# A change to a kernel

A Trainium2 kernel in raw Bass. Each change is traced through the code before it is run; then its result is given, and at the end why.

## The inputs

From the reference program:

~~~python
kernel_name = 'mk_seq_postln_d4_jaxref_r8_20bae8'
~~~

The reference program's inputs, by name, type and shape:

~~~text
L0_attn_x: float32 [4, 512, 128]
L0_attn_Wq: float32 [1024, 128]
L0_attn_Wk: float32 [1024, 128]
L0_attn_Wv: float32 [1024, 128]
L0_attn_Wa: float32 [1024, 128]
L0_attn_ba: float32 [1024]
L0_attn_Wb: float32 [16, 128]
L0_attn_bb: float32 [16]
L0_attn_Wg: float32 [1024, 128]
L0_attn_Wo: float32 [128, 1024]
L0_attn_qcw: float32 [1024, 1, 4]
L0_attn_qcb: float32 [1024]
L0_attn_kcw: float32 [1024, 1, 4]
L0_attn_kcb: float32 [1024]
L0_attn_vcw: float32 [1024, 1, 4]
L0_attn_vcb: float32 [1024]
L0_attn_ln_w: float32 [64]
L0_attn_ln_b: float32 [64]
L0_ffn_w1_w: float32 [512, 128]
L0_ffn_w1_s: float32 [512]
L0_ffn_w2_w: float32 [512, 128]
L0_ffn_w2_s: float32 [512]
L0_ffn_h1_w: float32 [512, 512]
L0_ffn_h1_s: float32 [512]
L0_ffn_h2_w: float32 [512, 512]
L0_ffn_h2_s: float32 [512]
L0_ffn_w3_w: float32 [128, 512]
L0_ffn_w3_s: float32 [128]
L1_attn_Wq: float32 [128, 128]
L1_attn_bq: float32 [128]
L1_attn_Wk: float32 [128, 128]
L1_attn_bk: float32 [128]
L1_attn_Wv: float32 [128, 128]
L1_attn_bv: float32 [128]
L1_attn_Wo: float32 [128, 128]
L1_attn_bo: float32 [128]
L1_attn_Wpk: float32 [128, 128]
L1_attn_bpk: float32 [128]
L1_attn_Wpq: float32 [128, 128]
L1_attn_bpq: float32 [128]
L1_attn_rel_emb: float32 [128, 128]
L1_ffn_t_emb: float32 [4, 128]
L1_ffn_sw1: float32 [128, 256]
L1_ffn_sb1: float32 [256]
L1_ffn_sw3: float32 [128, 256]
L1_ffn_sb3: float32 [256]
L1_ffn_sw2: float32 [256, 128]
L1_ffn_sb2: float32 [128]
L1_ffn_w1: float32 [8, 128, 128]
L1_ffn_b1: float32 [8, 128]
L1_ffn_w2: float32 [8, 128, 128]
L1_ffn_b2: float32 [8, 128]
L2_attn_time_maa_x: float32 [1, 1, 128]
L2_attn_time_maa_w: float32 [1, 1, 128]
L2_attn_time_maa_k: float32 [1, 1, 128]
L2_attn_time_maa_v: float32 [1, 1, 128]
L2_attn_time_maa_r: float32 [1, 1, 128]
L2_attn_time_maa_w1: float32 [128, 128]
L2_attn_time_maa_w2: float32 [4, 32, 128]
L2_attn_time_decay: float32 [1, 1, 128]
L2_attn_time_decay_w1: float32 [128, 64]
L2_attn_time_decay_w2: float32 [64, 128]
L2_attn_time_faaaa: float32 [8, 16]
L2_attn_W_r: float32 [128, 128]
L2_attn_W_k: float32 [128, 128]
L2_attn_W_v: float32 [128, 128]
L2_attn_W_o: float32 [128, 128]
L2_attn_ln_g: float32 [128]
L2_attn_ln_b: float32 [128]
L2_ffn_W: float32 [128, 128]
L2_ffn_b: float32 [128]
L2_ffn_V_r: float32 [128, 32]
L2_ffn_C: float32 [128, 32]
L3_attn_wq: float32 [128, 128]
L3_attn_wk: float32 [128, 128]
L3_attn_wv: float32 [128, 128]
L3_ffn_Ws1: float32 [128, 512]
L3_ffn_bs1: float32 [512]
L3_ffn_Ws2: float32 [256, 128]
L3_ffn_bs2: float32 [128]
L3_ffn_We1: float32 [12, 128, 768]
L3_ffn_be1: float32 [12, 768]
L3_ffn_We2: float32 [12, 384, 128]
L3_ffn_be2: float32 [12, 128]
L3_ffn_Wr: float32 [128, 12]
L3_ffn_br: float32 [12]
~~~

## The kernel

This version passes the check below. Parts that the changes do not touch are left out, as marked.

~~~python
import itertools
from contextlib import ExitStack
import numpy as np
import concourse.bass as bass
from concourse import mybir
F32 = mybir.dt.float32
BF16 = mybir.dt.bfloat16
ALU = mybir.AluOpType
ACT = mybir.ActivationFunctionType
AXX = mybir.AxisListType.X
P = 128
B, T = 4, 512
N = B * T
PAD = 3
TAIL = 64
EPS = 1e-5
class Chip:
    def __init__(self, nc, ctx, dram):
        self.nc, self.ctx, self.dram = nc, ctx, dram
        self.X = self.sb("X", [P, B, PAD + T + TAIL])
        self.R = self.sb("R", [P, B, T])
        self.ones_mean = self.sb("ones_mean", [P, P])
        self.ident = self.sb("ident", [P, P])
        self.eps = self.sb("eps", [P, 1])
# ... lines 25 to 31 stand in the diff
        return self.ctx.enter_context(self.nc.semaphore(name))
    def block(self, ctx):
        return ctx.enter_context(self.nc.Block())
def load_start(c):
    loaded = c.sem("start_loaded")
    zeroed = c.sem("start_zeroed")
    with ExitStack() as ctx:
        block = c.block(ctx)
        @block.sync
        def _(eng):
            eng.wait_ge(zeroed, 1)
            for b in range(B):
                eng.dma_start(c.X[:, b, PAD:PAD + T], c.dram["xT"][:, b, :]).then_inc(loaded, 16)
# ... lines 45 to 47 left out
        def _(eng):
            eng.memset(c.X[:, :, PAD + T:], 0.0)
            eng.memset(c.X[:, :, 0:PAD], 0.0).then_inc(zeroed, 1)
            eng.memset(c.ones_mean[:, :], 1.0 / P)
            eng.memset(c.eps[:, :], EPS)
def layernorm(c, loads):
# ... lines 54 to 60 stand in the diff
        D = c.sb(f"ln_D{base}", [P, B, T], ctx)
        Q = c.sb(f"ln_Q{base}", [P, B, T], ctx)
        block = c.block(ctx)
        @block.sync
# ... lines 65 to 68 left out
        def _(eng):
            def mean_of(b):
                eng.matmul(c.ps[:, b, :], c.ones_mean[:, :], c.R[:, b, :], start=True, stop=True).then_inc(mean, 1)
            def variance(b):
                eng.wait_ge(squared, base + b + 1)
                eng.matmul(c.ps[:, 4 + b, :], c.ones_mean[:, :], Q[:, b, :], start=True, stop=True).then_inc(var, 1)
            mean_of(0)
            mean_of(1)
            mean_of(2)
            variance(0)
# ... lines 79 to 88 stand in the diff
                eng.wait_ge(mean, base + b + 1)
                eng.tensor_tensor(D[:, b, :], c.R[:, b, :], c.ps[:, b, :], ALU.subtract).then_inc(centred, 1)
# ... lines 91 to 96 stand in the diff
        @block.scalar
        def _(eng):
            def square(b):
                eng.wait_ge(centred, base + b + 1)
                eng.activation(Q[:, b, :], D[:, b, :], ACT.Square).then_inc(squared, 1)
            def root(b):
                eng.wait_ge(var, base + b + 1)
                eng.activation(Q[:, b, :], c.ps[:, 4 + b, :], ACT.Ln, bias=c.eps[:, 0:1]).then_inc(log, 1)
                eng.wait_ge(log, base + b + 1)
                eng.activation(Q[:, b, :], Q[:, b, :], ACT.Exp, scale=-0.5).then_inc(rstd, 1)
# ... lines 107 to 111 left out
        if pool_blanks:
# ... lines 113 to 128 left out
def ternary_ffn(c):
# ... lines 130 to 132 left out
    loaded, tiles = c.sem("tf_loaded"), c.sem("tf_tiles")
# ... lines 134 to 150 left out
    SPAN, ROW = 64, 256
    c.bands = [[c.nc.dram_tensor(f"da_bands{i}{j}", (UNITS * P * ROW,), F32, kind="Internal").ap() for j in range(2)] for i in range(2)]
    with ExitStack() as ctx:
# ... lines 154 to 159 left out
        G = c.sb("tf_G", [P, HT, T], ctx)
# ... lines 161 to 163 left out
        pairs = [(w1[:, :], d["tf_w1"]), (w2[:, :], d["tf_w2"]), (s[:, :], d["tf_s"]), (h1[:, :, :], d["tf_h1"]),
                 (h2[:, :, :], d["tf_h2"]), (w3[:, :, :], d["tf_w3"])]
# ... lines 166 to 237 left out
def hashed_ffn(c):
    d = c.dram
    E, HS = 8, 2
# ... lines 241 to 243 left out
    loaded, tiles, outs = c.sem("hf_loaded"), c.sem("hf_tiles"), c.sem("hf_outs")
    silus, gelus, gated = c.sem("hf_silus"), c.sem("hf_gelus"), c.sem("hf_gated")
    prepared, scaled, chain = c.sem("hf_prepared"), c.sem("hf_scaled"), c.sem("hf_chain")
    with ExitStack() as ctx:
# ... lines 248 to 253 left out
        bias = c.sb("hf_bias", [P, 2 * HS + 1 + 2 * E], ctx)
        b_out = c.sb("hf_b_out", [P, 3 * E], ctx)
        G = c.sb("hf_G", [P, B, HS, T], ctx)
# ... lines 257 to 259 left out
        pairs = [(sw1[:, :], d["hf_sw1"]), (sw3[:, :], d["hf_sw3"]), (sw2[:, :, :], d["hf_sw2"]), (w1[:, :, :], d["hf_w1"]),
                 (w2[:, :, :], d["hf_w2"]), (bias[:, :], d["hf_bias"])]
# ... lines 262 to 294 left out
        def _(eng):
            eng.wait_ge(loaded, 16 * len(pairs))
            for b in range(B):
                for m in range(HS):
                    eng.wait_ge(tiles, 4 * b + 2 * m + 1)
                    eng.activation(G[:, b, m, :], c.ps[:, 4 * (b % 2) + 2 * m, :], ACT.Silu,
                                   bias=bias[:, m:m + 1]).then_inc(silus, 1)
            for r in range(E):
                for j, e in enumerate((first[r], second[r])):
                    n = 2 * r + j
                    eng.wait_ge(tiles, 4 * B + n + 1)
                    eng.activation(EH[:, r, j, :], c.ps[:, n % 8, 0:B * C], ACT.Gelu,
                                   bias=bias[:, B1 + e:B1 + e + 1]).then_inc(gelus, 1)
            eng.wait_ge(prepared, 1)
            for r in range(E):
                eng.wait_ge(outs, r + 1)
                eng.activation(O[:, r, :], c.ps[:, r, 0:B * C], ACT.Identity, scale=0.25,
                               bias=b_out[:, 2 * E + r:2 * E + r + 1]).then_inc(scaled, 1)
# ... lines 313 to 335 left out
def lowrank_ffn(c):
    d = c.dram
    RANK = 32
    loaded, merged, weight, tiles = c.sem("lf_loaded"), c.sem("lf_merged"), c.sem("lf_weight"), c.sem("lf_tiles")
    with ExitStack() as ctx:
        W = c.sb("lf_W", [P, P], ctx)
        V = c.sb("lf_V", [RANK, P], ctx)
        C = c.sb("lf_C", [RANK, P], ctx)
        bias = c.sb("lf_b", [P, 1], ctx)
        M = c.sb("lf_M", [P, P], ctx)
        pairs = [(W[:, :], d["lf_W"]), (V[:, :], d["lf_V"]), (C[:, :], d["lf_C"]), (bias[:, :], d["lf_b"])]
# ... lines 347 to 364 left out
def routed_ffn(c):
    d = c.dram
    E, HR, HS = 12, 3, 2
# ... lines 368 to 371 left out
    ROW = P + 2
# ... lines 373 to 379 left out
    with ExitStack() as ctx:
# ... lines 381 to 387 left out
        bias = c.sb("rf_bias", [P, E * 2 * HR + 2 * HS + 1], ctx)
# ... lines 389 to 400 left out
        both = c.sb("rf_both", [P, NT, E], ctx)
# ... lines 402 to 409 left out
        count = c.sb("rf_count", [P, E], ctx)
        ends = c.sb("rf_ends", [P, E], ctx)
# ... lines 412 to 415 left out
        rows = ctx.enter_context(c.nc.sbuf_tensor("rf_rows", [P, 2, NT], U32))
# ... lines 417 to 424 left out
        G = c.sb("rf_G", [P, 2, HR, P], ctx)
        A = c.sb("rf_A", [P, 2, HR, P], ctx)
# ... lines 427 to 432 left out
        pairs = [(Wr[:, :], d["rf_Wr"]), (br[:, :], d["rf_br"]), (order[:, :], d["rf_order"]), (marks[:, :], d["rf_marks"]),
                 (below[:, :], d["rf_below"]), (going_on[:, :], d["rf_going_on"]), (limits[:, :], d["rf_limits"]),
                 (numbers[:, :], d["rf_numbers"]), (experts[:, :], d["rf_experts"]),
                 (be2[:, :], d["rf_be2"]), (bias[:, :], d["rf_bias"]), (Ws1[:, :, :], d["rf_Ws1"]), (Ws2[:, :, :], d["rf_Ws2"])]
# ... lines 437 to 439 left out
        ps = c.ps
# ... lines 441 to 479 left out
        def _(eng):
            def shared_first(b):
                X = c.X[:, b, PAD:PAD + T]
# ... lines 483 to 568 left out
        def _(eng):
# ... lines 570 to 590 left out
            def gelu(j):
# ... lines 592 to 594 left out
                for m in range(HR):
                    ins = eng.activation(G[:, j % 2, m, :], ps[:, 2 + j % 2, m * P:(m + 1) * P], ACT.Gelu, bias=offset[:, j, HR + m:HR + m + 1])
# ... lines 597 to 605 left out
        def _(eng):
            steps = [0]
            def step(ins):
# ... lines 609 to 700 left out
            for j in range(SLOTS):
# ... lines 702 to 705 left out
                for m in range(HR):
                    ins = eng.scalar_tensor_tensor(A[:, j % 2, m, :], ps[:, 4 + j % 2, m * P:(m + 1) * P], offset[:, j, m:m + 1], G[:, j % 2, m, :],
# ... lines 708 to 716 left out
def rwkv_attention(c):
    d = c.dram
    HS = 16
    DEEP = 4
    BEHIND = 3
    loaded, chain = c.sem("rw_loaded"), c.sem("rw_chain")
# ... lines 723 to 725 left out
    with ExitStack() as ctx:
# ... lines 727 to 735 left out
        heads = c.sb("rw_heads", [P, P], ctx)
# ... lines 737 to 747 left out
        S = c.sb("rw_S", [P, DEEP, 1 + T], ctx)
        rS = c.sb("rw_rS", [P, DEEP, T], ctx)
        Y = c.sb("rw_Y", [P, T], ctx)
        centred = c.sb("rw_centred", [P, T], ctx)
        Q = c.sb("rw_Q", [P, 2, T], ctx)
        pairs = [(maa[:, :], d["rw_maa"]), (w1[:, :], d["rw_w1"]), (w2[:, :], d["rw_w2"]), (dw1[:, :], d["rw_dw1"]),
                 (dw2[:, :], d["rw_dw2"]), (Wrkv[:, :, :], d["rw_Wrkv"]), (Wo[:, :], d["rw_Wo"]),
                 (spread[:, :, :], d["rw_spread"]), (gather[:, :, :], d["rw_gather"]), (heads[:, :], d["rw_heads"])]
# ... lines 756 to 764 left out
        def _(eng):
# ... lines 766 to 787 left out
            def keys(b):
                eng.wait_ge(chain, b * STEPS + 8)
                eng.matmul(turn(1), Wrkv[:, 0, :], mix[:, 1, :], start=True, stop=True).then_inc(pe_done, 1)
# ... lines 791 to 1047 left out
HEADS = 16
DH = P // HEADS
QUAD = 4
GROUPS = HEADS // QUAD
QT = T // P
UNITS = QT * QUAD
def rotary_attention(c):
    d = c.dram
    NITER = B * GROUPS
    SIDES, PARTS, ROWS = 2, 3, 64
# ... lines 1058 to 1072 left out
    with ExitStack() as ctx:
# ... lines 1074 to 1077 left out
        F = c.sb("ra_F", [P, SIDES, T], ctx)
# ... lines 1079 to 1084 left out
        V = c.sb("ra_V", [P, 2, QT, GROUPS, P], ctx)
        PT = c.sb("ra_PT", [P, 2, QUAD, T], ctx)
# ... lines 1087 to 1089 left out
        ps = c.ps
# ... lines 1091 to 1103 left out
        c.pool_blanks, c.vector_blanks = rotary_pool_blanks, rotary_vector_blanks
# ... lines 1105 to 1352 left out
                eng.tensor_tensor(F[:, j, :], tmp[:, 2 * j, :], tmp[:, 2 * j + 1, :], ALU.add).then_inc(s["pooled"], 1)
            def rest(b, j):
                eng.wait_ge(s["cast"], 2 * (b * SIDES + j) + 1)
                eng.tensor_tensor(F[:, j, :], F[:, j, :], split[:, j, 0, :], ALU.subtract).then_inc(s["pooled"], 1)
# ... lines 1357 to 1395 left out
                eng.tensor_tensor(F[:, j, :], tmp[:, 2 * j, :], tmp[:, 2 * j + 1, :], ALU.add).then_inc(s["pooled"], 1)
            def first_rest(j):
                eng.wait_ge(s["cast"], 2 * j + 1)
                eng.tensor_tensor(F[:, j, :], F[:, j, :], split[:, j, 0, :], ALU.subtract).then_inc(s["pooled"], 1)
# ... lines 1400 to 1452 left out
def relative_attention(c):
    d, nc = c.dram, c.nc
    SPAN, BAND = 64, 192
    ROW = SPAN + BAND
    WIDE = 3 * SPAN + P
    NITER = B * GROUPS
    TOTAL = NITER * UNITS
    LAST = NITER * QT
    AHEAD, BEHIND, STAGES, RING = 5, 2, 3, 6
    LEAD = AHEAD * QUAD
# ... lines 1463 to 1477 stand in the diff
    PK, PQ = 2, 3
    parts = [nc.dram_tensor(f"da_parts{i}", (SIDES, GROUPS, BLOCKS * QUAD * DH, T), BF16, kind="Internal").ap() for i in range(2)]
    steps = [nc.dram_tensor(f"da_steps{i}", (2 * HEADS, PARTS, T), BF16, kind="Internal").ap() for i in range(2)]
    table_parts = nc.dram_tensor("da_table_parts", (2, BLOCKS, P, BAND), BF16, kind="Internal").ap()
    fixed_parts = nc.dram_tensor("da_fixed_parts", (HEADS, PARTS, BAND), BF16, kind="Internal").ap()
    def skewed(buf, t, half):
        first = (t * QUAD * P + half * 64) * ROW + SPAN
        return bass.AP(buf.tensor, buf.offset + first, [[ROW - 1, 64], [P * ROW, QUAD], [1, BAND]])
    def bf16(name, shape, ctx):
        return ctx.enter_context(nc.sbuf_tensor(name, shape, BF16))
    with ExitStack() as ctx:
        W = c.sb("da_W", [P, 3, P], ctx)
        place = c.sb("da_place", [P, GROUPS, P], ctx)
        bias = c.sb("da_bias", [P, 4], ctx)
        bv = c.sb("da_bv", [P, P], ctx)
        bo = c.sb("da_bo", [P, 1], ctx)
        heads = c.sb("da_heads", [P, HEADS], ctx)
        PT = c.sb("da_PT", [P, 2, QUAD, T], ctx)
        early = PT[:, :, :, :].rearrange("p s h t -> p (s h t)")
        rel = early[:, 0:256].rearrange("p (k x) -> p k x", k=2)
        Wp = early[:, 256:512].rearrange("p (k x) -> p k x", k=2)
        pairs = [(Wp, d["da_Wp"]), (rel, d["da_rel"]), (bias[:, :], d["da_bias"]), (W[:, :, :], d["da_W"]), (heads[:, :], d["da_heads"]),
                 (bv[:, :], d["da_bv"]), (bo[:, :], d["da_bo"]), (place[:, :, :], d["da_place"])]
        AT = bf16("da_AT", [P, HEADS, BAND], ctx)
        Q = bf16("da_Q", [P, 2, GROUPS, QUAD, T], ctx)
        K = bf16("da_K", [P, GROUPS, QUAD, T], ctx)
        QL, QU = Q[:, 0, :, :, :], Q[:, 1, :, :, :]
        packed_ones = 1.0019378662109375
        def operand(tile, first, last):
            return tile[first:last, :, :, :].rearrange("p g h t -> p (g h t)")
        def clear(eng, rows, value):
            eng.memset(rows.bitcast(F32), value).then_inc(s["cleared"], 1)
        def half_ones(eng, half):
            clear(eng, QL[FIXED:P, half * GROUPS // 2:(half + 1) * GROUPS // 2, :, :].rearrange("p g h t -> p (g h t)"), packed_ones)
        def relative_pool_blanks(eng):
# ... lines 1513 to 1527 stand in the diff
        step_split = bf16("da_step_split", [2 * HEADS, PARTS, T], ctx)
        V = c.sb("da_V", [P, 2, QT, P + 24], ctx)
        AB = c.sb("da_AB", [P, STAGES, QUAD, 2, BAND], ctx)
        window = c.sb("da_window", [P, RING * QUAD, P + 2 * SPAN], ctx)
        across = c.sb("da_across", [P, RING * QUAD * WIDE + SPAN], ctx)
        top = c.sb("da_top", [P, UNITS], ctx)
        E = c.sb("da_E", [P, 2, T], ctx)
        total = c.sb("da_total", [P, 2, UNITS], ctx)
        inverse = c.sb("da_inverse", [P, UNITS], ctx)
        wide = c.sb("da_wide", [P, UNITS, 32], ctx)
# ... lines 1538 to 1547 stand in the diff
        PACKS = 4
        BLOCK = QUAD * DH * T
        WRITES = len(REPEATED) + len(CYCLED)
# ... lines 1551 to 1557 stand in the diff
            return m, u, m // GROUPS, m % GROUPS, u // QUAD, u % QUAD
        def score_bank(U):
            return (0, 1, 5)[U % 3]
# ... lines 1561 to 1567 stand in the diff
        def mixing(u):
            if u in (6, 7, 8):
                return 0, {6: (0,), 7: (1,), 8: (2, 3)}[u]
            if u < 5:
# ... lines 1572 to 1575 left out
        def written(m):
# ... lines 1577 to 1583 left out
        def wide_tile(t):
            return wide[:, t * QUAD:(t + 1) * QUAD, :].rearrange("p h c -> p (h c)")
        def copied(eng, U):
            eng.wait_ge(s["probs_s" if U % 2 else "probs_v"], U // 2 + 1)
        @block.sync
        def _(eng):
            def group(m, side):
                buf = parts[m // GROUPS % 2][side, m % GROUPS]
# ... lines 1592 to 1613 stand in the diff
                if m >= GROUPS:
                    eng.wait_ge(s["scores"], UNITS * (m - GROUPS + 1))
                eng.wait_ge(s["written"], written(m))
                for tile, side in ((K, KEYS), (QL, QUERIES)):
                    buf, at = group(m, side)
                    eng.dma_start(tile[0:ROWS, g, :, :].rearrange("p h t -> p (h t)"), bass.AP(buf, at, [[QUAD * T, ROWS], [1, QUAD * T]]))\
                       .then_inc(packed, 16)
                src = steps[b % 2]
                for i, dst in enumerate((QU[ROWS:ROWS + PARTS, g, :, :], K[UPPER:UPPER + PARTS, g, :, :])):
                    some = bass.AP(src.tensor, src.offset + (i * HEADS + g * QUAD) * PARTS * T, [[T, PARTS], [PARTS * T, QUAD], [1, T]])
                    eng.dma_start(dst, some).then_inc(packed, 16)
            def write_tables():
                eng.wait_ge(s["tables"], JUMPED + 4)
                for first, count in CYCLED:
                    eng.dma_start(table_parts[0, first:first + count].rearrange("i p x -> p i x"), table_split[:, 0, 0:count, :])\
                       .then_inc(s["loaded"], 16)
                for part, first, times in REPEATED:
                    eng.dma_start(table_parts[1, first:first + times].rearrange("i p x -> p i x"),
                                  table_split[:, 1, part, :].unsqueeze(1).to_broadcast([P, times, BAND])).then_inc(s["loaded"], 16)
                eng.wait_ge(s["tables"], TABLED)
                eng.dma_start(fixed_parts, fixed_split[:, :, :]).then_inc(s["loaded"], 16)
            def write_bands(j):
                M, t = j // QT, j % QT
                eng.wait_ge(s["ab_copied"], (j + 1) * QUAD)
                for side in range(2):
                    buf = c.bands[M % 2][side]
                    dst = bass.AP(buf.tensor, buf.offset + t * QUAD * P * ROW + (0 if side else SPAN), [[ROW, P], [P * ROW, QUAD], [1, BAND]])
                    eng.dma_start(dst, AB[:, j % STAGES, :, side, :]).then_inc(s[f"wrote{j % STAGES}"], 16)
            def read_windows(j):
# ... lines 1643 to 1650 left out
                units = across[:, 0:RING * QUAD * WIDE].rearrange("p (u x) -> p u x", x=WIDE)[:, :, SPAN:]
                for dst, buf in ((window, c.bands[m % 2][0]), (units, c.bands[m % 2][1])):
                    for half in range(2):
                        eng.dma_start(dst[64 * half:64 * half + 64, first:first + QUAD, SPAN * half:SPAN * half + BAND], skewed(buf, t, half))\
                           .then_inc(s[f"windows{j % 2}"], 16)
# ... lines 1656 to 1661 stand in the diff
            for j in range(AHEAD):
                write_bands(j)
                if j == 0:
                    pack(1)
                elif j <= AHEAD - BEHIND:
# ... lines 1667 to 1687 left out
        def _(eng):
# ... lines 1689 to 1745 left out
            def mix(S, blocks):
                m, t = S // QT, S % QT
                b, g = m // GROUPS, m % GROUPS
                if blocks[0] == 0:
                    if t == 0:
                        eng.wait_ge(s["sided"], SIDED * (b + 1))
                        if m:
                            eng.wait_ge(s["normed"], m)
                    copied(eng, S * QUAD + QUAD - 2)
                    copied(eng, S * QUAD + QUAD - 1)
                for k in blocks:
                    for h in range(QUAD):
                        first = (g * QUAD + h) * DH
                        mm = eng.matmul(ps[32 * h:32 * h + 32, MIX_BANK, t * P:(t + 1) * P], V[:, b % 2, k, first:first + 32],
# ... lines 1760 to 1762 left out
            def invert(m):
                eng.wait_ge(s["wide"], widened(m))
                if m:
                    eng.wait_ge(s["added_up"], m + 1)
                if m % GROUPS == 0 and m // GROUPS + 1 < B:
                    eng.wait_ge(s["sided"], SIDED * (m // GROUPS + 2))
                for t in range(QT):
                    mm = eng.transpose(ps[:, SIDE_BANK, t * P:(t + 1) * P], wide_tile(t), c.ident[:, :])
                mm.then_inc(s["wide_t"], 1)
# ... lines 1772 to 1788 stand in the diff
            score(0)
            score(1)
            for m in range(NITER + 1):
                b, g = m // GROUPS, m % GROUPS
                for u in range(UNITS):
# ... lines 1794 to 1809 left out
                    if g == 0 and b + 1 < B and m < NITER:
                        if u == 11:
                            if m:
                                eng.wait_ge(s["added_up"], m + 1)
                            prepared(b + 1, 0, Wq)
# ... lines 1815 to 1819 left out
                    if g == 1 and b + 1 < B and u == 0:
                        eng.wait_ge(s["cast"], CASTS * (b + 1) + 3)
                        tokens(b + 1)
        @block.scalar
        def _(eng):
            def pack_tables():
                eng.wait_ge(s["loaded"], 16 * (len(pairs) + TABLE_WRITES))
                for g in range(GROUPS):
                    for side, tile in enumerate((AT, BT)):
                        src = table_parts[side]
# ... lines 1830 to 1836 stand in the diff
                              QL[FIXED:FIXED + PARTS, :, :, :].rearrange("p g h t -> p (g h t)")).then_inc(s["loaded"], 16)
            def high(b, j):
                eng.wait_ge(s["sided"], SIDED * b + j + 1)
                if b and j == 0:
                    eng.wait_ge(s["written"], written(GROUPS * b - 1))
                eng.activation(split[:, j, 0, :], F[:, j, :], ACT.Copy).then_inc(s["cast"], 1)
            def keep_steps(b):
                eng.wait_ge(s["projected"], projections(b, 3))
                src = ps[0:2 * HEADS, prepared_bank(b, 2), :]
                if b == 0:
                    eng.wait_ge(s["tables"], JUMPED)
                eng.activation(step, src, ACT.Identity, bias=jump[:, 0:1])
                eng.activation(step_split[:, 0, :], src, ACT.Identity, bias=jump[:, 0:1]).then_inc(s["cast"], 1)
            def middle(b, j, after):
                eng.wait_ge(s["pooled"], POOLED * b + after)
                eng.activation(split[:, j, 1, :], F[:, j, :], ACT.Copy).then_inc(s["cast"], 1)
            def band(v):
# ... lines 1854 to 1857 left out
                eng.activation(AB[:, j % STAGES, h, :, :], ps[:, band_bank(v), 0:2 * BAND].rearrange("p (k x) -> p k x", k=2), ACT.Copy)\
                   .then_inc(s["ab_copied"], 1)
            def exponential(U):
# ... lines 1861 to 1866 left out
                eng.activation(E[:, U % 2, :], ps[:, score_bank(U), :], ACT.Exp, bias=top[:, u:u + 1],
                               accum_out=total[:, m % 2, u:u + 1]).then_inc(s["exps"], 1)
            def copy(U):
# ... lines 1870 to 1873 left out
                eng.activation(PT[:, S % 2, h, :], ps[:, 2 + U % 2, :], ACT.Copy).then_inc(s["probs_s"], 1)
            def keep(m):
                eng.wait_ge(s["wide_t"], m + 1)
# ... lines 1877 to 1889 stand in the diff
            eng.activation(across[:, RING * QUAD * WIDE:], c.X[:, 0, PAD + T:PAD + T + SPAN], ACT.Copy)
            for half in range(2):
# ... lines 1892 to 1898 stand in the diff
                b, g = m // GROUPS, m % GROUPS
                for u in range(UNITS):
                    U = m * UNITS + u
# ... lines 1902 to 1917 left out
        def _(eng):
            def less(b, j, cast):
                eng.wait_ge(s["cast"], CASTS * b + cast)
                eng.tensor_tensor(F[:, j, :], F[:, j, :], split[:, j, 0, :], ALU.subtract).then_inc(s["pooled"], 1)
            def last(b, j, cast):
                eng.wait_ge(s["cast"], CASTS * b + cast)
                eng.tensor_tensor(split[:, j, 2, :], F[:, j, :], split[:, j, 1, :], ALU.subtract).then_inc(s["pooled"], 1)
            def prepare(b):
# ... lines 1926 to 1940 stand in the diff
                eng.tensor_copy(QU[0:ROWS, g, :, :].rearrange("p h t -> p (h t)").bitcast(F32),
                                QL[0:ROWS, g, :, :].rearrange("p h t -> p (h t)").bitcast(F32)).then_inc(s["wide"], 1)
            prepare(0)
# ... lines 1944 to 1946 left out
            for m in range(NITER):
# ... lines 1948 to 1953 left out
                eng.wait_ge(s["inverted"], m + 1)
                if m:
                    eng.wait_ge(s["wide_t"], m)
# ... lines 1957 to 1963 stand in the diff
            def settled():
                eng.wait_ge(s["tables"], count[0])
            def queries(b):
                eng.wait_ge(s["projected"], projections(b, 1))
                if b:
                    eng.wait_ge(s["pooled"], POOLED * b)
                eng.tensor_scalar(F[:, QUERIES, :], ps[:, prepared_bank(b, 0), :], ends[:, 0:1], scale, ALU.add, ALU.mult).then_inc(s["sided"], 1)
            def keys(b):
                eng.wait_ge(s["projected"], projections(b, 2))
                eng.tensor_scalar(F[:, KEYS, :], ps[:, prepared_bank(b, 1), :], bias[:, Wk:Wk + 1], None, ALU.add).then_inc(s["sided"], 1)
            def values(b):
                eng.wait_ge(s["projected"], projections(b, 4))
                if b >= 2:
                    eng.wait_ge(s["mixed"], QT * GROUPS * (b - 1))
                eng.tensor_tensor(V[:, b % 2, :, 0:P], ps[:, prepared_bank(b, 3), :].rearrange("p (k x) -> p k x", k=QT),
                                  bv[:, :].unsqueeze(1).to_broadcast([P, QT, P]), ALU.add).then_inc(s["sided"], 1)
# ... lines 1980 to 2003 left out
            def invert(m):
                eng.wait_ge(s["exps"], (m + 1) * UNITS)
                if m:
                    eng.wait_ge(s["wide"], widened(m - 1))
                eng.reciprocal(inverse[:, :], total[:, m % 2, :]).then_inc(s["inverted"], 1)
            def norm(m):
                eng.wait_ge(s["wide_c"], m + 1)
                eng.wait_ge(s["mixed"], (m + 1) * QT)
                if m:
                    eng.wait_ge(s["placed"], m)
                eng.tensor_tensor(ON[:, :], ps[:, MIX_BANK, :], IT[:, :], ALU.mult).then_inc(s["normed"], 1)
            def add(m):
# ... lines 2016 to 2055 stand in the diff
            eng.memset(window[0:64, :, SPAN + P:], 0.0)
            eng.tensor_scalar(c.R[:, :, :], c.X[:, :, PAD:PAD + T], bo[:, 0:1], None, ALU.add).then_inc(s["added_up"], 1)
            eng.wait_ge(s["added_up"], 1)
            for m in range(NITER + 1):
# ... lines 2060 to 2079 left out
def delta_attention(c):
    d = c.dram
    M = 8
    CP = 32
    NC = T // CP
    CH = 16
    SB = 8
    NP = B * M
    DK = 64
    XC = 2 * CH
    TAPS = PAD + 1
    I = 32
# ... lines 2092 to 2104 left out
    with ExitStack() as ctx:
# ... lines 2106 to 2124 left out
        GX = c.sb("dl_GX", [P, 2, 2 * GR, GR, XC // 2], ctx)
        Gflat = c.sb("dl_G", [P, GC * 4], ctx)
        G = Gflat[:, 0:2 * CP * CP].rearrange("p (x t) -> p x t", t=CP)
# ... lines 2128 to 2130 left out
        F = c.sb("dl_F", [P, 2, I, 2, SB + 1], ctx)
        FB = c.sb("dl_FB", [P, 2, I, 2, SB], ctx)
# ... lines 2133 to 2138 left out
        XP = c.sb("dl_XP", [P, 2, I, SB + 1], ctx)
# ... lines 2140 to 2144 left out
        D = c.sb("dl_D", [P, CP * NP], ctx)
        YX = D[:, 0:CH * I].rearrange("p (x i) -> p x i", i=I)
        Q = c.sb("dl_Q", [P, CP * NP], ctx)
        gate = c.sb("dl_gate", [P, CP, NP], ctx)
        back = D[:, CH * I:CH * I + B * CP].rearrange("p (b t) -> p b t", b=B)
        ends = [c.nc.dram_tensor(f"dl_ends{e}", (2, DK * I), F32, kind="Internal").ap() for e in range(2)]
        BB, LW, LB = 4 * M, 4 * M + 1, 4 * M + 2
        pairs = [(Wb[:, :, :], d["dl_Wb"]), (vec[:, :], d["dl_vec"]), (Wa[:, :], d["dl_Wa"])]
# ... lines 2153 to 2156 left out
        K, QQ, V, A = range(4)
        ORDER = (A, A, V, V, K, K, QQ, QQ)
        AV = 4
        ps = c.ps
# ... lines 2161 to 2396 left out
        def _(eng):
            scale = float(DK) ** -0.5
            def evacuate(m, first, last):
                for i in range(first, last):
                    w, half = ORDER[i], i % 2
                    eng.wait_ge(s["proj"], m * PROJ + i + 1)
                    for r in range(4 * half, 4 * half + 4):
# ... lines 2404 to 2411 left out
                        ins = eng.activation(dst, src, ACT.Sigmoid if w == A else ACT.Silu, bias=vec[:, w * M + r:w * M + r + 1])
                    ins.then_inc(s["evac"], 1)
            def scaled_keys(m):
                eng.wait_ge(s["evac"], m * PROJ + 6)
                for e in range(2):
                    span = slice(e * CH, (e + 1) * CH)
                    eng.activation(kqN[:, :, span, 0], kc[:, e, :, :], ACT.Copy, scale=scale)
                    ins = eng.activation(kkN[:, :, :, span], kc[:, e, :, :].unsqueeze(2).to_broadcast([P, NP, 2, CH]), ACT.Copy, scale=scale)
                ins.then_inc(s["kq"], 1)
            def later_products(m):
                eng.wait_ge(s["g"], 2 * m + 2)
                for n in range(GR):
                    ins = eng.activation(GX[:, :, :, n, :], later_ps[:, :: -1 if n % 2 else 1, :, n, :], ACT.Copy, scale=parity[:, 2 + n:3 + n])
# ... lines 2425 to 2435 left out
            def gates(n):
                eng.wait_ge(s["gate_ps"], n + 1)
                gv = gate[:, :, :].rearrange("p t (b m) -> p m b t", m=M)
                for m in range(M):
                    ins = eng.activation(gv[:, m, :, :], ps[:, 6 + m // 4, (m % 4) * P:(m % 4 + 1) * P].rearrange("p (b t) -> p b t", b=B),
                                         ACT.Sigmoid)
                ins.then_inc(s["gate"], 1)
            def deviation(n):
                eng.preload_act_table_set("natural_log_exp_and_others")
                eng.wait_ge(s["var"], n + 1)
                for k in range(2):
                    ins = eng.activation(Q[:, k * 512:(k + 1) * 512], ps[:, 6 + k, :], ACT.Ln, bias=c.eps[:, 0:1])
# ... lines 2448 to 2473 left out
            def lay_values(m, e):
# ... lines 2475 to 2477 left out
                for t in range(CH):
                    ins = eng.activation(bv[:, e, :, t], values[:, t, :], ACT.Copy, scale=beta_now[:, 0, t:t + 1])
                ins.then_inc(s["laid"], 1)
            def scale_decays(m, e):
# ... lines 2482 to 2484 left out
                for t in range(CH):
                    ins = eng.activation(FB[:, e, :, t // SB, t % SB], F[:, e, :, t // SB, t % SB], ACT.Copy, scale=beta_now[:, 1, t:t + 1])
# ... lines 2487 to 2539 left out
        def _(eng):
            LINKS = 3 * SB - 1
# ... lines 2542 to 2580 left out
            def inputs(j, e, u, at):
                times = slice(u * CH, (u + 1) * CH)
                mine, queries = XP[:, 0, :, 1:][:, :, ::-1], XP[:, 1, :, 0:SB][:, :, ::-1]
# ... lines 2584 to 2623 left out
            def steps(n, e, u):
                base = (4 * n + 2 * e + u) * (LINKS + 1) + 1
                first = u * SB
                mine = Z[:, :, first:first + SB]
                count = [0]
# ... lines 2629 to 2631 left out
                def settled():
                    eng.wait_ge(s["chain"], base + count[0])
                settled()
                link(eng.tensor_tensor(mine[:, :, 0], XP[:, 0, :, SB], aT[:, e, :, u, 2], ALU.mult))
                for t in range(SB):
# ... lines 2637 to 2644 left out
                    x, keys, seen = 2 * (at + t) + 1, slice(at, at + t + 1), mine[:, :, 0:t + 1]
# ... lines 2646 to 2736 left out
        for _ in stage:
# ... lines 2738 to 2750 left out
def laid_out(a):
# ... lines 2752 to 2803 left out
    D = "L1_attn_"
# ... lines 2805 to 2810 left out
    rel = g[D + "rel_emb"].T
    o |= {"da_rel": np.stack([rel, rel[:, ::-1]], axis=1), "da_bo": columns(g[D + "bo"])}
    o["da_place"] = placed_rows(g[D + "Wo"].T)
    D = "L0_attn_"
# ... lines 2815 to 2833 left out
    same = (np.arange(P)[:, None] // 64 == np.arange(P)[None, :] // 64).astype(np.float32)
# ... lines 2835 to 2858 left out
~~~

## The check

Each version is built for the chip and then run in the instruction-level simulator with its race detector on. The run must end, and the outputs must be finite and agree with the reference within bounds. A version can fail by a data race, a semaphore race, a deadlock, NaN or inf, wrong values, a read of memory that it has not written, or a refusal by the build. The simulator fills memory that was never written with NaN and refuses most reads of bytes that still belong to an earlier tile. The race detector takes semaphore waits and drains, with what follows from them, as order. Queue order serves between TensorE's matmuls and transposes, except in the row-tile case below; on another engine it does not order a compute instruction's write after an earlier compute instruction's read, whatever the distance. It also counts as data races, when nothing orders them, two engines on one PSUM bank and 32-partition quadrant, reads included; two matmuls from different row tiles of one tiling mode into one bank and quadrant; and two Pool instructions in which different Q7 cores both read or both write the same 16 partitions, the cores being counted from each operand's start partition. A wait on an engine's compute instruction covers its earlier compute instructions. Most reads of SBUF or PSUM bytes last written under another tensor's name are refused, padding included.

## Change 1, to the kernel above

~~~diff
--- before.py
+++ after.py
@@ -25,7 +25,7 @@
         self.ps = ctx.enter_context(nc.psum_tensor("ps", [P, 8, 512], F32))
         self.norms = 0
         self.past = self.sem("past")
-        self.pool_blanks = self.vector_blanks = None
+        self.pool_blanks = self.vector_blanks = self.tensor_tables = self.vector_tables = None
     def sb(self, name, shape, ctx=None):
         return (ctx or self.ctx).enter_context(self.nc.sbuf_tensor(name, shape, F32))
     def sem(self, name):
@@ -54,7 +54,8 @@
     base = B * c.norms
     c.norms += 1
     pool_blanks, vector_blanks = c.pool_blanks, c.vector_blanks
-    c.pool_blanks = c.vector_blanks = None
+    tensor_tables, vector_tables = c.tensor_tables, c.vector_tables
+    c.pool_blanks = c.vector_blanks = c.tensor_tables = c.vector_tables = None
     mean, centred, squared, var, log, rstd = (c.ln[n] for n in (
         "ln_mean", "ln_centred", "ln_squared", "ln_var", "ln_log", "ln_rstd"))
     with ExitStack() as ctx:
@@ -79,10 +80,14 @@
             mean_of(3)
             for b in range(1, B):
                 variance(b)
-            for b in range(B):
-                eng.wait_ge(centred, base + b + 1)
-                eng.matmul(c.ps[:, b, :], c.ones_mean[:, :], c.R[:, b, :], start=True, stop=True)
-            eng.matmul(c.ps[:, 0, :], c.ones_mean[:, :], c.R[:, 0, :], start=True, stop=True)
+            if tensor_tables:
+                eng.wait_ge(centred, base + B)
+                tensor_tables(eng)
+            else:
+                for b in range(B):
+                    eng.wait_ge(centred, base + b + 1)
+                    eng.matmul(c.ps[:, b, :], c.ones_mean[:, :], c.R[:, b, :], start=True, stop=True)
+                eng.matmul(c.ps[:, 0, :], c.ones_mean[:, :], c.R[:, 0, :], start=True, stop=True)
         @block.vector
         def _(eng):
             for b in range(B):
@@ -91,6 +96,8 @@
             if vector_blanks:
                 vector_blanks(eng)
             for b in range(B):
+                if vector_tables:
+                    vector_tables(eng, b)
                 eng.wait_ge(rstd, base + b + 1)
                 eng.wait_ge(centred, base + b + 1)
                 eng.tensor_tensor(c.X[:, b, PAD:PAD + T], D[:, b, :], Q[:, b, :], ALU.mult)
@@ -1463,15 +1470,15 @@
     PARTS, BLOCKS, ROWS, FIXED, UPPER = 3, 8, 64, 96, 67
     QUERIES, KEYS = range(2)
     SIDES = 2
-    SELECTED = 10
-    JUMPED = SELECTED + 3
+    CHOSEN, SELECTED, JUMPED = 6, 11, 13
     TABLED = JUMPED + 4 + 4
-    CLEARED, BLANKED = 9, 2
+    CLEARED, BLANKED = 8, 2
+    QUERIES_SPLIT, KEYS_SPLIT = 4, 3
     CASTS, POOLED, SIDED, PROJECTED = 5, 7, 3, 4
     TABLE_PRODUCTS = 2
     names = ("loaded", "written", "packed0", "packed1", "wrote0", "wrote1", "wrote2", "windows0", "windows1", "projected", "ab", "cleared",
              "scores", "probs_t", "mixed", "wide_t", "placed", "tables", "sided", "maxima", "probs_v", "inverted",
-             "normed", "added_up", "cast", "ab_copied", "exps", "probs_s", "wide_c", "pooled", "wide", "blanked")
+             "normed", "added_up", "cast", "ab_copied", "exps", "probs_s", "wide_c", "pooled", "wide", "blanked", "emptied")
     s = {n: c.sem("da_" + n) for n in names}
     scale = (DH * 3) ** -0.5
     Wq, Wk, Wv = range(3)
@@ -1513,15 +1520,58 @@
             clear(eng, operand(K, ROWS, FIXED), packed_ones)
             clear(eng, operand(K, FIXED, P), 0.0)
             half_ones(eng, 0)
-        def relative_vector_blanks(eng):
-            clear(eng, operand(QU, ROWS, P), 0.0)
+            eng.wait_ge(s["cleared"], 3)
             clear(eng, AT[ROWS:, :, :].rearrange("p h x -> p (h x)"), 0.0)
-        c.pool_blanks, c.vector_blanks = relative_pool_blanks, relative_vector_blanks
-        yield [(s["loaded"], pairs)]
+            eng.wait_ge(s["cleared"], 4)
+            half_ones(eng, 1)
         ends = c.sb("da_ends", [P, 1], ctx)
         chosen = c.sb("da_chosen", [P, HEADS], ctx)
         raised = c.sb("da_raised", [P, 2, 2, HEADS], ctx)
         jump = c.sb("da_jump", [2 * HEADS, 1], ctx)
+        ps = c.ps
+        pkq = early[:, 512:768].rearrange("p (k x) -> p k x", k=2)
+        tables = early[:, 768:1152].rearrange("p (k x) -> p k x", k=2)
+        fixed = early[0:HEADS, 2048:2240]
+        A_table, B_table = tables[:, 0, :], tables[:, 1, :]
+        count = [0]
+        def relative_tensor_tables(eng):
+            eng.wait_ge(s["loaded"], 16 * len(pairs))
+            eng.matmul(ps[:, 1, 0:P], Wp[:, 0, :], rel[:, 0, :], start=True, stop=True)
+            eng.matmul(ps[:, 1, P:2 * P], Wp[:, 1, :], rel[:, 1, :], start=True, stop=True).then_inc(s["projected"], 1)
+            for _ in range(4):
+                eng.matmul(ps[:, 3, :], c.ones_mean[:, :], c.R[:, 0, :], start=True, stop=True)
+            eng.wait_ge(s["tables"], CHOSEN)
+            eng.matmul(ps[0:HEADS, 2, 0:BAND], chosen[:, :], tables[:, 0, :], start=True, stop=True).then_inc(s["projected"], 1)
+            for _ in range(4):
+                eng.matmul(ps[:, 3, :], c.ones_mean[:, :], c.R[:, 0, :], start=True, stop=True)
+        def relative_vector_tables(eng, b):
+            def table(ins):
+                count[0] += 1
+                ins.then_inc(s["tables"], 1)
+            def settled():
+                eng.wait_ge(s["tables"], count[0])
+            pk, pq = pkq[:, 0, :], pkq[:, 1, :]
+            pk_low, pk_up, pq_low, pq_up = pk[:, 0:1], pk[:, P - 1:P], pq[:, P - 1:P], pq[:, 0:1]
+            if b == 0:
+                table(eng.memset(raised[:, :, :, :], 0.0))
+                table(eng.memset(jump[:, :], 0.0))
+                eng.wait_ge(s["loaded"], 16 * len(pairs))
+                eng.wait_ge(s["projected"], 1)
+                table(eng.tensor_tensor(pkq[:, :, :], ps[:, 1, 0:2 * P].rearrange("p (k x) -> p k x", k=2),
+                                        bias[:, PK:PQ + 1].unsqueeze(2).to_broadcast([P, 2, P]), ALU.add))
+                settled()
+            elif b == 1:
+                table(eng.tensor_scalar(chosen[:, :], heads[:, :], pq_low, -scale, ALU.mult, ALU.mult))
+                table(eng.tensor_scalar(A_table[:, 0:P], pk, pk_low, None, ALU.subtract))
+                table(eng.tensor_scalar(A_table[:, P:], pk_up.to_broadcast([P, BAND - P]), pk_low, None, ALU.subtract))
+                assert count[0] == CHOSEN, count
+                table(eng.tensor_tensor(ends[:, 0:1], bias[:, Wq:Wq + 1], pq_low, ALU.add))
+            elif b == 2:
+                table(eng.tensor_scalar(B_table[:, 0:SPAN + 1], pq_up.to_broadcast([P, SPAN + 1]), pq_low, scale, ALU.subtract, ALU.mult))
+                table(eng.tensor_scalar(B_table[:, SPAN + 1:], pq[:, 0:P - 1], pq_low, scale, ALU.subtract, ALU.mult))
+                settled()
+        c.pool_blanks, c.tensor_tables, c.vector_tables = relative_pool_blanks, relative_tensor_tables, relative_vector_tables
+        yield [(s["loaded"], pairs)]
         BT = bf16("da_BT", [P, HEADS, BAND], ctx)
         F = c.sb("da_F", [P, SIDES, T], ctx)
         split = bf16("da_split", [P, SIDES, PARTS, T], ctx)
@@ -1538,10 +1588,7 @@
         IT = c.sb("da_IT", [P, T], ctx)
         ON = c.sb("da_ON", [P, T], ctx)
         step = IT[0:2 * HEADS, :]
-        pkq = early[:, 512:768].rearrange("p (k x) -> p k x", k=2)
-        tables = early[:, 768:1152].rearrange("p (k x) -> p k x", k=2)
         table_split = early[:, 1152:1728].bitcast(BF16).rearrange("p (k a x) -> p k a x", k=2, a=PARTS)
-        fixed = early[0:HEADS, 2048:2240]
         fixed_split = early[0:HEADS, 2240:2528].bitcast(BF16).rearrange("p (a x) -> p a x", a=PARTS)
         REPEATED = ((0, 0, 3), (1, 3, 3), (2, 6, 2))
         CYCLED = ((0, 3), (3, 3), (6, 2))
@@ -1551,7 +1598,6 @@
         TABLE_WRITES, TABLE_PACKS = len(REPEATED) + len(CYCLED) + 1, 2 * GROUPS + 1
         READY = 16 * (len(pairs) + TABLE_WRITES + TABLE_PACKS + 1)
         MIX_BANK, AB_BANK, SIDE_BANK = 4, 6, 7
-        ps = c.ps
         block = c.block(ctx)
         def where(U):
             m, u = U // UNITS, U % UNITS
@@ -1561,7 +1607,7 @@
         def band_bank(v):
             return MIX_BANK if v < LEAD and v % 2 else AB_BANK
         def projections(b, i):
-            return TABLE_PRODUCTS + PROJECTED * b + i if b else (2, 3, 5, 6)[i - 1]
+            return TABLE_PRODUCTS + PROJECTED * b + i
         def turned(U, first):
             at = slot(U) * WIDE + SPAN + first
             return across[:, at:at + P]
@@ -1592,22 +1638,23 @@
                 return buf.tensor, buf.offset
             def write_queries(m):
                 b, g = m // GROUPS, m % GROUPS
-                eng.wait_ge(s["pooled"], POOLED * (b + 1))
+                eng.wait_ge(s["pooled"], POOLED * b + QUERIES_SPLIT)
                 buf, at = group(m, QUERIES)
                 rows = slice(g * QUAD * DH, (g + 1) * QUAD * DH)
                 for part, first, times in REPEATED:
                     dst = bass.AP(buf, at + first * BLOCK, [[T, QUAD * DH], [BLOCK, times], [1, T]])
                     eng.dma_start(dst, split[rows, QUERIES, part, :].unsqueeze(1).to_broadcast([QUAD * DH, times, T])).then_inc(s["written"], 16)
+                if g == 0:
+                    eng.wait_ge(s["pooled"], POOLED * (b + 1))
+                    eng.dma_start(steps[b % 2], step_split[:, :, :]).then_inc(s["written"], 16)
             def write_keys(m):
                 b, g = m // GROUPS, m % GROUPS
-                eng.wait_ge(s["pooled"], POOLED * b + 6)
+                eng.wait_ge(s["pooled"], POOLED * b + KEYS_SPLIT)
                 buf, at = group(m, KEYS)
                 rows = slice(g * QUAD * DH, (g + 1) * QUAD * DH)
                 for first, count in CYCLED:
                     dst = bass.AP(buf, at + first * BLOCK, [[T, QUAD * DH], [BLOCK, count], [1, T]])
                     eng.dma_start(dst, split[rows, KEYS, 0:count, :]).then_inc(s["written"], 16)
-                if g == 0:
-                    eng.dma_start(steps[b % 2], step_split[:, :, :]).then_inc(s["written"], 16)
             def pack(m):
                 b, g = m // GROUPS, m % GROUPS
                 packed = s[f"packed{m % 2}"]
@@ -1656,6 +1703,7 @@
             write_tables()
             write_keys(0)
             write_queries(0)
+            eng.wait_ge(s["emptied"], 1)
             pack(0)
             write_keys(1)
             write_queries(1)
@@ -1772,17 +1820,13 @@
             def put(m):
                 eng.wait_ge(s["normed"], m + 1)
                 eng.matmul(ps[:, SIDE_BANK, :], place[:, m % GROUPS, :], ON[:, :], start=True, stop=True).then_inc(s["placed"], 1)
-            eng.wait_ge(s["loaded"], 16 * len(pairs))
-            eng.matmul(ps[:, 5, 0:P], Wp[:, 0, :], rel[:, 0, :], start=True, stop=True)
-            eng.matmul(ps[:, 5, P:2 * P], Wp[:, 1, :], rel[:, 1, :], start=True, stop=True).then_inc(s["projected"], 1)
             prepared(0, 0, Wq)
             prepared(0, 1, Wk)
-            eng.wait_ge(s["tables"], SELECTED)
-            eng.matmul(ps[0:HEADS, 6, 0:BAND], chosen[:, :], tables[:, 0, :], start=True, stop=True).then_inc(s["projected"], 1)
             steps_up(0)
             tokens(0)
             eng.wait_ge(s["loaded"], READY)
             eng.wait_ge(s["cleared"], CLEARED)
+            eng.wait_ge(s["emptied"], 1)
             for v in range(LEAD):
                 band(v)
             eng.wait_ge(s["blanked"], BLANKED)
@@ -1830,7 +1874,10 @@
                         src = bass.AP(src.tensor, src.offset + g * QUAD * DH * BAND, [[P * BAND, BLOCKS], [QUAD * BAND, DH], [1, QUAD * BAND]])
                         heads_of = slice(g * QUAD, (g + 1) * QUAD)
                         eng.dma_start(tile[0:ROWS, heads_of, :].rearrange("p h x -> p (h x)"), src).then_inc(s["loaded"], 16)
+                zeros = c.X[ROWS:FIXED, 0, PAD + T:PAD + T + SPAN].unsqueeze(1).to_broadcast([FIXED - ROWS, GROUPS * QUAD * T // (2 * SPAN), SPAN])
+                eng.activation(operand(QL, ROWS, FIXED).bitcast(F32).rearrange("p (k x) -> p k x", x=SPAN), zeros, ACT.Copy).then_inc(s["cleared"], 1)
                 eng.wait_ge(s["cleared"], CLEARED)
+                eng.wait_ge(s["emptied"], 1)
                 src = bass.AP(fixed_parts.tensor, fixed_parts.offset, [[BAND, PARTS], [PARTS * BAND, HEADS], [1, BAND]])
                 eng.dma_start(AT[FIXED:FIXED + PARTS, :, :], src).then_inc(s["loaded"], 16)
                 eng.dma_start(QU[UPPER:UPPER + PARTS, :, :, :].rearrange("p g h t -> p (g h t)"),
@@ -1877,13 +1924,12 @@
                 if m:
                     eng.wait_ge(s["normed"], m)
                 eng.activation(IT[:, :], ps[:, SIDE_BANK, :], ACT.Copy).then_inc(s["wide_c"], 1)
-            zeros = c.X[ROWS:FIXED, 0, PAD + T:PAD + T + SPAN].unsqueeze(1).to_broadcast([FIXED - ROWS, GROUPS * QUAD * T // (2 * SPAN), SPAN])
-            eng.activation(operand(QL, ROWS, FIXED).bitcast(F32).rearrange("p (k x) -> p k x", x=SPAN), zeros, ACT.Copy).then_inc(s["cleared"], 1)
             for j in range(SIDES):
                 high(0, j)
             keep_steps(0)
             middle(0, KEYS, 1)
             middle(0, QUERIES, 2)
+            pack_tables()
             blank = c.X[:, 0, PAD + T:PAD + T + SPAN].unsqueeze(1).to_broadcast([P, RING * QUAD, SPAN])
             units = across[:, 0:RING * QUAD * WIDE].rearrange("p (u x) -> p u x", x=WIDE)
             eng.activation(units[:, :, 0:SPAN], blank, ACT.Copy)
@@ -1892,7 +1938,6 @@
                 corner = units[64 - 64 * half:128 - 64 * half, :, SPAN + (P + SPAN) * half:2 * SPAN + (P + SPAN) * half]
                 eng.activation(corner, blank[64 - 64 * half:128 - 64 * half, :, :], ACT.Copy)\
                    .then_inc(s["blanked"], 1)
-            pack_tables()
             for v in range(LEAD):
                 band(v)
             for m in range(NITER + 1):
@@ -1926,15 +1971,15 @@
                 eng.wait_ge(s["projected"], projections(b, 3))
                 less(b, KEYS, 2)
                 less(b, QUERIES, 2)
-                eng.wait_ge(s["cast"], CASTS * b + 3)
-                eng.tensor_tensor(step, step, step_split[:, 0, :], ALU.subtract).then_inc(s["pooled"], 1)
-                eng.wait_ge(s["pooled"], POOLED * b + 3)
-                eng.tensor_copy(step_split[:, 1, :], step).then_inc(s["pooled"], 1)
-                eng.wait_ge(s["pooled"], POOLED * b + 4)
-                eng.tensor_tensor(step_split[:, 2, :], step, step_split[:, 1, :], ALU.subtract).then_inc(s["pooled"], 1)
             def complete(b):
                 last(b, KEYS, 4)
                 last(b, QUERIES, 5)
+                eng.wait_ge(s["cast"], CASTS * b + 3)
+                eng.tensor_tensor(step, step, step_split[:, 0, :], ALU.subtract).then_inc(s["pooled"], 1)
+                eng.wait_ge(s["pooled"], POOLED * b + 5)
+                eng.tensor_copy(step_split[:, 1, :], step).then_inc(s["pooled"], 1)
+                eng.wait_ge(s["pooled"], POOLED * b + 6)
+                eng.tensor_tensor(step_split[:, 2, :], step, step_split[:, 1, :], ALU.subtract).then_inc(s["pooled"], 1)
             def double(m):
                 g = m % GROUPS
                 eng.wait_ge(s[f"packed{m % 2}"], 16 * PACKS * (m // 2 + 1))
@@ -1957,7 +2002,6 @@
                 eng.tensor_copy(wide[:, :, :], inverse[:, :].unsqueeze(2).to_broadcast([P, UNITS, 32])).then_inc(s["wide"], 1)
         @block.vector
         def _(eng):
-            count = [0]
             def table(ins):
                 count[0] += 1
                 ins.then_inc(s["tables"], 1)
@@ -2016,40 +2060,23 @@
                 b = m // GROUPS
                 eng.wait_ge(s["placed"], m + 1)
                 eng.tensor_tensor(c.R[:, b, :], c.R[:, b, :], ps[:, SIDE_BANK, :], ALU.add).then_inc(s["added_up"], 1)
-            table(eng.memset(raised[:, :, :, :], 0.0))
-            table(eng.memset(jump[:, :], 0.0))
-            half_ones(eng, 1)
-            eng.memset(V[:, :, :, P:], 0.0).then_inc(s["cleared"], 1)
-            eng.wait_ge(s["loaded"], 16 * len(pairs))
-            eng.wait_ge(s["projected"], 1)
-            table(eng.tensor_tensor(pkq[:, :, :], ps[:, 5, 0:2 * P].rearrange("p (k x) -> p k x", k=2),
-                                    bias[:, PK:PQ + 1].unsqueeze(2).to_broadcast([P, 2, P]), ALU.add))
-            settled()
-            pk, pq = pkq[:, 0, :], pkq[:, 1, :]
-            pk_low, pk_up, pq_low, pq_up = pk[:, 0:1], pk[:, P - 1:P], pq[:, P - 1:P], pq[:, 0:1]
-            A_table, B_table = tables[:, 0, :], tables[:, 1, :]
-            table(eng.tensor_tensor(ends[:, 0:1], bias[:, Wq:Wq + 1], pq_low, ALU.add))
-            table(eng.tensor_scalar(chosen[:, :], heads[:, :], pq_low, -scale, ALU.mult, ALU.mult))
-            table(eng.tensor_scalar(A_table[:, 0:P], pk, pk_low, None, ALU.subtract))
-            table(eng.tensor_scalar(A_table[:, P:], pk_up.to_broadcast([P, BAND - P]), pk_low, None, ALU.subtract))
-            table(eng.tensor_scalar(B_table[:, 0:SPAN + 1], pq_up.to_broadcast([P, SPAN + 1]), pq_low, scale, ALU.subtract, ALU.mult))
-            settled()
-            queries(0)
             table(eng.tensor_scalar(raised[:, QUERIES, 0, :], heads[:, :], A_table[:, P:P + 1], None, ALU.mult))
             table(eng.tensor_scalar(raised[:, KEYS, 1, :], heads[:, :], B_table[:, 0:1], None, ALU.mult))
             assert count[0] == SELECTED, count
-            keys(0)
-            table(eng.tensor_scalar(B_table[:, SPAN + 1:], pq[:, 0:P - 1], pq_low, scale, ALU.subtract, ALU.mult))
-            eng.wait_ge(s["projected"], TABLE_PRODUCTS + 2)
-            table(eng.tensor_copy(fixed[:, :], ps[0:HEADS, 6, 0:BAND]))
+            eng.wait_ge(s["projected"], TABLE_PRODUCTS)
+            table(eng.tensor_copy(fixed[:, :], ps[0:HEADS, 2, 0:BAND]))
             settled()
             table(eng.tensor_copy(jump[0:HEADS, :], fixed[:, P:P + 1]))
             assert count[0] == JUMPED, count
+            queries(0)
+            keys(0)
             three(tables[:, :, :], lambda i: table_split[:, :, i, :])
             settled()
             three(fixed[:, :], lambda i: fixed_split[:, i, :])
             assert count[0] == TABLED, count
             clear(eng, BT[ROWS:, :, :].rearrange("p h x -> p (h x)"), 0.0)
+            eng.memset(operand(QU, ROWS, P).bitcast(F32), 0.0).then_inc(s["emptied"], 1)
+            eng.memset(V[:, :, :, P:], 0.0).then_inc(s["cleared"], 1)
             values(0)
             eng.wait_ge(s["pooled"], POOLED)
             eng.memset(window[64:128, :, 0:SPAN], 0.0)
~~~

### Trace

1. Hunks in order.
- Chip and `layernorm`: two more hooks. The PE filler loop becomes `wait centred base+B` plus `tensor_tables`. VectorE calls `vector_tables(eng, b)` before each product.
- Constants: `CHOSEN, SELECTED, JUMPED = 6, 11, 13`, `CLEARED` 8, and a new semaphore `emptied`.
- Table work moves to the norm block, with PSUM banks 1, 2 and 3. The `yield` moves behind four small tensors. Pool clears AT and the second half of the ones.
- `projections` loses its special case for b = 0.
- `write_queries` takes the step DMA, and pooled thresholds change.
- `pack(0)`, PE and `pack_tables` wait on `emptied`. The ScalarE zeroing of QL moves into `pack_tables`, which now precedes the blanks.
- Pool: the step split moves from `prepare` to `complete`.
- VectorE: the table prologue shrinks and QU is zeroed there.

2. Is the order of Pool clears sound? The K rows 64 to 95 clear starts at partition 64. K[96:] and `half_ones` start at 96, so core 0 has 96..111. AT[64:] gives 96..111 to core 2. `wait cleared 3` precedes it and `wait cleared 4` follows it, before `half_ones(eng, 1)` returns 96..111 to core 0. Both changes of core are behind waits, and only Pool raises `cleared` in that block.

3. The `cleared` total: Pool 3 + AT 1 + half_ones 1 = 5, ScalarE QL 6, VectorE BT 7, V 8. This equals `CLEARED` = 8. QU counts once in `emptied`.

4. The `tables` count by hand. b=0: raised 1, jump 2, pkq 3, settled. b=1: chosen 4, A 5, A 6 (the assert holds), ends 7. b=2: B 8, B 9, settled at 9. Attention block: raised 10 and 11 (SELECTED), fixed 12, settled, jump 13 (JUMPED). `three` on the tables ends at 17, as the assert on TABLED = 21 expects with four more. `count` is now the outer list. The loop name `count` inside `write_keys` and `write_tables` is local to those functions, so it does not rebind it.

5. Can the norm block deadlock? PE issues all `mean_of` and `variance`, waits `centred base+4`, waits the pair loads, then issues bank 1 and raises `projected` to 1. VectorE at b=0 waits `projected` 1, having issued all four centred subtractions first. PE then waits `tables` 6, which VectorE reaches at b=1 after rstd for batch 0. That rstd depends only on variances already issued. The chain closes without a cycle.

6. PSUM in that block: ScalarE reads banks 4..7 (`4 + b`). VectorE's reads of banks 0..3 are complete at `centred base+4`. PE then writes bank 1, which VectorE reads after `projected` 1. The fillers write bank 3 and the chosen product bank 2, neither of which VectorE reads there. The two matmuls in bank 1 use disjoint columns, and neither accumulates.

7. Are operands written before their first read? `chosen` and all 192 columns of `tables[:, 0, :]` are covered by `tables` 6. pkq is settled before the slices are used. rel, Wp, bias and heads come with `loaded`. ends, chosen, raised and jump are now allocated before the yield, so the norm's D and Q do not take their bytes. pkq, tables and fixed lie inside PT, which already stood before it. Growth while the norm runs is a few hundred bytes.

8. `projected`: tables 1 and 2, then prepared 3 and 4, steps 5, tokens 6. `projections(0, i)` = 2 + i gives 3, 4, 5, 6. For b=1 the first is 7. VectorE waits for `TABLE_PRODUCTS` = 2 before copying bank 2 to `fixed`.

9. Question: does `prepared(0, 0)` or `prepared(0, 1)` write bank 2 while VectorE reads it for `fixed`? The definition of `prepared_bank` is left out, so the bank cannot be printed here. `steps_up(0)` needs F from `queries(0)` and `keys(0)`, issued after that copy. Only the first two projections could collide, and no shown line makes them do so. This stays a residual risk.

10. The removed PE wait on SELECTED: raised feeds `steps_up`. VectorE writes raised (10, 11) before `queries(0)` and `keys(0)`. A wait on their `sided` increments covers earlier VectorE instructions. The body's wait is left out, but it needs F in any case.

11. QU: VectorE zeroes rows 64..127, then raises `emptied`. `pack(0)` on sync writes QU rows 64..66 after that wait. `pack_tables` writes QU from row 67 after the same wait. PE reads after READY, `cleared` 8 and `emptied`. VectorE reaches the memset needing only `projected` 2, 3 and 4, so there is no circular wait. V's memset precedes `values(0)`, so ScalarE inside `pack_tables` gets `cleared` 8 without waiting for tokens.

12. ScalarE start: high, keep_steps (JUMPED, then `projected` 5), the middles (pooled 1, 2), then pack_tables. The table loads come from sync's `write_tables` at 17 and 21, which depend on VectorE alone. The QL zeroing of rows 64..95 touches neither the ones at 96 nor `pack`'s rows 0..63. The blanks come later and still raise `blanked` to 2.

13. Pooled: less 1, 2; last KEYS 3; last QUERIES 4; step 5, copy after 5 gives 6, subtract after 6 gives 7. `write_keys` waits 3 and `write_queries` 4. Step DMAs wait 7b + 7. DMAs on `written` per group are unchanged once both functions have run, and `pack` waits after both.

14. Question: does the scratch `step`, which is `IT[0:32]`, survive until `complete`? `keep(m)` overwrites IT. It waits `wide_t` m+1, which follows Pool's wide copy of m. The printed loop end shows that copy last, so `prepare` and `complete` sit in the omitted lines before it. If both run in the g = 0 trip, the step reads precede the copy and hence `keep`. If `complete` ran one trip later it would race, but the printed lines do not show that. The needed casts 4 and 5 come from ScalarE's middles.

15. Forecast: every count and new wait traced here meets its constant. The riskiest new access is Pool's later read of `step` inside IT, which the wide copy and `wide_t` chain closes if `complete` shares the trip. Next is the read of bank 2 across the block boundary, whose deciding line is left out. No printed line leads to a failure, so a pass is forecast.

Verdict before the run: it passes the check (chance of passing: 77 in 100).

### Result

The version passed the check. It also gave the right result on a Trainium2 chip.

## Why change 1 passed

A near version failed with a data race:

~~~text
RaceCondition: Serialization hazard (Pool instruction with Q7 core 0 writing SBUF partitions 96-111 then Pool instruction with Q7 core 2 writing SBUF partitions 96-111): the earlier instruction is Pool instruction #7 and engine Pool is only synchronized with Pool instructions through #4 when the current instruction issues; two Q7 cores both reading, or both writing, the same 16 SBUF partitions at the same time can corrupt data and hang the Pool engine (seen on trn2 hardware). Make the Pool engine wait for the earlier instruction's completion before it issues the current one.
Earlier instruction:
[cut]
~~~

From that version to this one:

~~~diff
--- before.py
+++ after.py
@@ -1521,5 +1521,7 @@
             clear(eng, operand(K, FIXED, P), 0.0)
             half_ones(eng, 0)
+            eng.wait_ge(s["cleared"], 3)
             clear(eng, AT[ROWS:, :, :].rearrange("p h x -> p (h x)"), 0.0)
+            eng.wait_ge(s["cleared"], 4)
             half_ones(eng, 1)
         ends = c.sb("da_ends", [P, 1], ctx)
~~~

The easiest place to break is the longer series of Pool clears. `half_ones(eng, 0)` writes from `FIXED` = 96, so Q7 core 0 serves partitions 96-111. The added `AT[ROWS:, :, :]` clear starts at 64, so core 2 serves 96-111. The added `half_ones(eng, 1)` starts at 96 again and returns them to core 0.

The rule comes from the message and the stated check: two Pool instructions may not have different cores writing the same 16 partitions without a wait or a drain that orders them, and cores are counted from the operand's start partition. The Trainium skill's GPSIMD engine reference adds that consecutive Pool instructions are no barrier between cores.

`eng.wait_ge(s["cleared"], 3)` covers both K clears and the first `half_ones`. `eng.wait_ge(s["cleared"], 4)` covers the AT clear. Only Pool raises `cleared` in that block, so these values cannot be met by another engine.

The near version lacks exactly these two lines. Its message names core 0 then core 2 on 96-111, which fits `half_ones(eng, 0)` followed by the AT clear; that mapping is likely, as the message prints no source line. The reverse switch, from AT to `half_ones(eng, 1)`, has no message of its own.

The trace in hindsight. Step 2 decided it: it found the switches from core 0 to core 2 and back, and tied each to its wait.

Step 12 is false in "keep_steps (JUMPED, then `projected` 5)": `keep_steps(0)` waits `projected` 5 first and then `tables` `JUMPED` = 13. Its "which depend on VectorE alone" is also false: `tables` 17 and 21 come after VectorE's waits on PE's `projected` 2, 3 and 4. The conclusion does not change.

Steps 9 and 10 rest on left-out bodies: `prepared_bank`, and the guess that `steps_up` needs F. Step 14 rests on the unprinted calls of `complete` and the later calls of `prepare`; only `prepare(0)` is printed, before the loop. The pass settles for the checker that bank 2 and `step` inside IT meet no reported race. The chip result was right too, which does not prove those orders by itself.

To carry over. When clears with different start partitions are added or moved onto Pool, work out which Q7 core serves each shared 16-partition group, and check for a completion wait or a drain at every change of core.
